# A change to a kernel

A Trainium2 kernel in raw Bass. Each change is traced through the code before it is run; then its result is given, and at the end why.

## The inputs

The reference program's inputs, by name, type and shape:

~~~text
x: float32 [3125, 256]
src: int32 [53125]
dst: int32 [53125]
edge_attr_3: float32 [53125, 3]
L0_gnn_W: float32 [256, 256]
L0_gnn_a_src: float32 [8, 32]
L0_gnn_a_dst: float32 [8, 32]
L0_gnn_edge_W: float32 [256, 3]
L0_gnn_edge_b: float32 [256]
L0_gnn_bias: float32 [256]
L1_gnn_W1l: float32 [256, 256]
L1_gnn_b1l: float32 [256]
L1_gnn_W1r: float32 [256, 256]
L1_gnn_W2l: float32 [256, 256]
L1_gnn_b2l: float32 [256]
L1_gnn_W2r: float32 [256, 256]
L1_gnn_W3l: float32 [256, 256]
L1_gnn_b3l: float32 [256]
L1_gnn_W3r: float32 [256, 256]
L2_gnn_W: float32 [256, 256]
L2_gnn_b: float32 [256]
L3_gnn_W0: float32 [256, 256]
L3_gnn_al0: float32 [4, 64]
L3_gnn_ar0: float32 [4, 64]
L3_gnn_b0: float32 [256]
L3_gnn_W1: float32 [256, 256]
L3_gnn_al1: float32 [4, 64]
L3_gnn_ar1: float32 [4, 64]
L3_gnn_b1: float32 [256]
~~~

## The kernel

This version passes the check below. Parts that the changes do not touch are left out, as marked.

~~~python
import concourse.bass as bass
from concourse import mybir
from contextlib import ExitStack
F32 = mybir.dt.float32
I32 = mybir.dt.int32
BF16 = mybir.dt.bfloat16
ALU = mybir.AluOpType
ACT = mybir.ActivationFunctionType
AX = mybir.AxisListType
N, E, D = 3125, 53125, 256
P = 128
FC = D // P
TILES = -(-E // P)
TILES += -TILES % 32
PAD_E = TILES * P
NPAD = -(-N // (5 * P)) * 5 * P
CW = 4 * P
CHUNKS = [(0, P)] + [(lo, CW) for lo in range(P, NPAD, CW)]
NCH = len(CHUNKS)
ROW_OF = [lo // P for lo, _ in CHUNKS]
ROWS = NPAD // P
WIDE = NPAD + P
BIG = 1.0e30
EPS = 1e-5
TW = D + 16
T = 8
NG = TILES // T
SLOTS = T + 1
LAYERS = [("gat_edge", 8, D + 16), ("sum", 0, D), ("sum", 0, D), ("sum", 0, D), ("sum", 0, D),
          ("gat", 4, D + 8), ("gat", 4, D + 8)]
NL = len(LAYERS)
ATT = [l for l in range(NL) if LAYERS[l][0] != "sum"]
LN_STAGES = [0, 3, 4, 6]
ROOT_STAGES = [0, 1, 2, 3]
# ... lines 35 to 44 stand in the diff
HEAD = D // 8 + 1
ASIDE = 16 * (4 + 3 * 4)
SUM_BUFS = 4
ROW_BUFS = [SUM_BUFS] * NL
PENS = 3 * P + 1
TQ = TILES // 4
PARTS = 3
# ... lines 52 to 55 left out
def gnn_program(nc, a, out, stop):
    last_stage = NL - 1 if stop is None else stop
    ctx = ExitStack()
    with ctx:
        def sb(name, shape, dt=F32):
            return ctx.enter_context(nc.sbuf_tensor(name, shape, dt))
        def sem(name):
            return ctx.enter_context(nc.semaphore(name))
        xT = sb("xT", [P, FC, NPAD])
        rT = sb("rT", [P, FC, NPAD])
        acc = sb("acc", [P, FC, WIDE])
        den = sb("den", [9, WIDE])
        inv = sb("inv", [9, 2, CW])
# ... lines 69 to 71 left out
        norm = sb("norm", [P, NPAD])
        w_table = [sb(f"w_table{s}", [P, FC, TW if s in (0, 5, 6) else D]) for s in range(NL)]
# ... lines 74 to 78 left out
        iota = sb("iota", [P, T * P])
        rank = sb("rank", [P, 1])
        ident16 = sb("ident16", [P, P], BF16)
        mean_w = sb("mean_w", [P, P])
# ... lines 83 to 86 left out
        head_col = {8: sb("head_col8", [P, FC, 8]), 4: sb("head_col4", [P, FC, 4])}
        deg_row = sb("deg_row", [9, P])
# ... lines 89 to 91 left out
        last = sb("last", [1, NG], I32)
        windows = sb("windows", [1, NG], I32)
        local = sb("local", [P, TILES])
        tile_at = sb("tile_at", [TQ, 4], I32)
        rows = sb("rows", [P, 4 * T * TW])
# ... lines 97 to 99 left out
        split = sb("split", [P, 2, 4, 4 * PARTS], BF16)
# ... lines 101 to 127 left out
        sum_hot = attr_all[:, :].rearrange("p (b t n) -> p b t n", b=2, t=T)
# ... lines 129 to 136 left out
        carry_row = sb("carry_row", [1, 2 * (8 * SLOTS + 1)])
        carry_th = sb("carry_th", [1, 2, 64])
# ... lines 139 to 156 stand in the diff
        sum_ps = [[ps[:, 2 + 2 * b + f, 0:P] for f in range(FC)] for b in range(2)]
        sums_ps = [ps[:, 2 + 2 * b:4 + 2 * b, 0:P] for b in range(2)]
# ... lines 159 to 174 left out
        tables = [nc.dram_tensor(f"table{l}", (NPAD, LAYERS[l][2]), F32, kind="Internal").ap() for l in range(NL)]
        scores = {l: nc.dram_tensor(f"scores{l}", (NPAD, 4 * PARTS), BF16, kind="Internal").ap() for l in (5, 6)}
# ... lines 177 to 181 left out
        loaded = sem("loaded")
        consts = sem("consts")
        built = sem("built")
# ... lines 185 to 201 left out
        split_ready = sem("split_ready")
# ... lines 203 to 208 left out
        tile_ready = sem("tile_ready")
# ... lines 210 to 234 left out
        inv_ready = sem("inv_ready")
        den_bc = sem("den_bc")
        v_ready = sem("v_ready")
        mean_ready = sem("mean_ready")
        c_ready = sem("c_ready")
# ... lines 240 to 242 left out
        rstd_ready = sem("rstd_ready")
        std_ready = sem("std_ready")
        to_act = sem("to_act")
        from_act = sem("from_act")
# ... lines 247 to 262 stand in the diff
            def enter(self, i, per):
                self.i, self.per, self.k = i, per, 0
# ... lines 265 to 272 left out
            def wait(self, at):
                self.eng.wait_ge(self.s, at)
# ... lines 275 to 280 left out
        def wait_alone(eng, s, value):
            eng.wait_ge(s, value)
            eng.sem_inc(passed, 1)
        def pair_loop(eng, step):
            for par in range(2):
                step(par, 0, par)
            with eng.Fori(1, NG // 2 - 1) as i:
                for par in range(2):
                    step(2 * i + par, i, par)
            for par in range(2):
                step(NG - 2 + par, NG // 2 - 1, par)
# ... lines 292 to 307 left out
        def row_banks(i, s, last):
            nk = CHUNKS[i][1] // P
            if s in ROOT_STAGES and not last:
                return [(6 + k // 2, range(k, min(k + 2, nk))) for k in range(0, nk, 2)]
            return [(4 + k, range(k, k + 1)) for k in range(nk)]
        def further_windows(eng, g, body):
            n = eng.value_load(windows[0:1, bass.ds(g, 1)], min_val=1, max_val=T)
            with eng.If(n > 1):
# ... lines 316 to 339 stand in the diff
            return rows[:, at:at + T * W].rearrange("p (t w) -> p t w", t=T)
        def rows_landed(eng, l, par, h):
            eng.wait_ge(src_landed[par], LANDED_BEFORE[l][par] + (h + 1) * 16 * T)
        def gat_loop(eng, step, chain=None, per=0):
# ... lines 344 to 365 left out
        def edge_pe(pe, l, turns, sum_turns):
            mm = nc.tensor.matmul
# ... lines 368 to 492 left out
        def sum_pe(pe, l, turns, sum_turns):
            mm = nc.tensor.matmul
            pe.wait_ge(row_out, ROWS * (l + 1))
            mean = l in MEAN_LAYERS
# ... lines 497 to 505 left out
                    ins = nc.tensor.transpose(sum_ps[par % 2][f], node_sums[:, par % 2, f * P:(f + 1) * P], ident[:, :])
                return ins
# ... lines 508 to 514 stand in the diff
                node_sums_of(par).then_inc(node_ready, 1)
# ... lines 516 to 528 left out
        def gat_pe(pe, l, turns, sum_turns):
            mm = nc.tensor.matmul
# ... lines 531 to 628 left out
        def node_pe(pe, s):
            mm = nc.tensor.matmul
            cb, rb = NCH * (s + 1), ROWS * (s + 1)
            last = s == last_stage
# ... lines 633 to 637 left out
            if s in LN_STAGES:
                lb = NCH * LN_STAGES.index(s)
            def source(i):
                lo, n = CHUNKS[i]
# ... lines 642 to 674 stand in the diff
                pe.wait_ge(sq_ready, lb + i + 1)
                if i > 0:
                    pe.wait_ge(st_ready, NCH * s + i)
                for k in range(n // P):
                    for f in range(FC):
                        ins = mm(ps[:, 2, k:k + 1], t[i % 2][:, f, k * P:(k + 1) * P], mean_w[:, 0:1],
                                 start=f == 0, stop=f == 1)
                ins.then_inc(var_ready, 1)
# ... lines 683 to 689 stand in the diff
                    pe.wait_ge(root_held, NCH * ROOT_STAGES.index(s) + i)
                wr = w_root[s + 1] if s < 3 else w_table[4]
                x = source(i)
                for f in range(FC):
# ... lines 694 to 704 stand in the diff
                        ins = table_row(x, k, ps[:, b, (k - held[0]) * D:(k - held[0]) * D + w])
                    ins.then_inc(row_ready, len(held))
            def table_row(x, k, into):
# ... lines 708 to 710 left out
                else:
                    for f in range(FC):
# ... lines 713 to 747 stand in the diff
            def hot(g, par, half):
                if half == 0:
                    if isinstance(g, int) and g == 0:
                        act.wait_ge(consts, CONSTS)
# ... lines 752 to 761 left out
            def encoded(m, q):
                at = 4 * m + q
                act.wait_ge(enc_ready, at + 1)
                if not (isinstance(at, int) and at < 2):
                    act.wait_ge(prod_ready, at - 1)
# ... lines 767 to 855 left out
        def sum_act(act, l):
            def step(g, h, par):
                act.wait_ge(windows_done, NG * l + g - 1)
                wait_alone(act, node_ready, NG * l + g + 1)
                if l == MEAN_LAYERS[0]:
                    nc.scalar.activation(mean_of[:, bass.ds(g, 1)], ps[:, 0, par:par + 1], ACT.Copy).then_inc(mean_held, 1)
# ... lines 862 to 865 left out
        def node_act(act, s):
            cb, rb = NCH * (s + 1), ROWS * (s + 1)
            last = s == last_stage
            w = D if last else LAYERS[s + 1][2]
            if s in LN_STAGES:
                lb = NCH * LN_STAGES.index(s)
            if s in FROM_ACT_STAGES:
                fb = NCH * FROM_ACT_STAGES.index(s)
# ... lines 874 to 902 stand in the diff
                    for f in range(FC):
                        if s < 3:
                            ins = nc.scalar.activation(acc[:, f, lo:lo + n], ps[:, 4 + f, 0:n], ACT.Identity,
                                                       bias=bias[:, s + 1, f:f + 1])
# ... lines 907 to 935 stand in the diff
            TH = T * H
# ... lines 937 to 939 left out
            def turned_hots(x, j, h):
                par, turn = pair_of(j, h)
                dve.wait_ge(high_landed[par], 16 * (turn + 1))
                V.tensor_scalar(edge_turned[:, par, :, :].rearrange("p t e -> p (t e)"), high_row[:, par, :], rank[:, 0:1],
                                None, ALU.is_equal).then_inc(edge_turned_ready, 1)
            def products(m, q):
                at = 4 * m + q
                dve.wait_ge(enc_copied, at + 1)
                dve.wait_ge(h_ready, at + 1)
                V.tensor_tensor(prod[:, q % 2, :, :], enc[:, q % 2, :, :], h_ps[:, :, H:TW], ALU.mult).then_inc(prod_ready, 1)
# ... lines 950 to 1094 left out
        def sum_dve(dve, l, turns, sum_turns):
            V = nc.vector
            node_reg = dve.alloc_register(f"node{l}")
            def make_onehot(g, k, w, par):
                return V.tensor_scalar(sum_hot[:, par % 2, k, :], iota[:, 0:P] if w is None else iota[:, bass.ds(w * P, P)],
                                       local[:, bass.ds(g * T + k, 1)], None, ALU.is_equal)
# ... lines 1101 to 1103 left out
            def add_group(g, par):
# ... lines 1105 to 1128 left out
                dve.sem_inc(windows_done, 1)
                dve.sem_inc(rows_free, 1)
            def hot_group(g, par):
# ... lines 1132 to 1145 stand in the diff
            V = nc.vector
            H = 4
# ... lines 1148 to 1152 left out
            def turned_hots(n, j, h):
                par, turn = pair_of(j, h)
                tables_landed(dve, l, par, turn)
                V.tensor_scalar(turned_hot[:, par, :, :].rearrange("p t e -> p (t e)"), high_row[:, par, :], rank[:, 0:1],
                                None, ALU.is_equal).then_inc(turned_hot_ready, 1)
            def edge_scores(n, b, h):
# ... lines 1159 to 1161 left out
                V.scalar_tensor_tensor(al3[:, 0:TH], al[:, 0:TH], 0.2, al[:, 0:TH], ALU.mult, ALU.max).then_inc(al_ready, 1)
# ... lines 1163 to 1262 left out
            ch.flat()
            gat_loop(dve, step, ch, GAT_STEPS)
# ... lines 1265 to 1271 stand in the diff
            if s in LN_STAGES:
                lb = NCH * LN_STAGES.index(s)
            if s in FROM_ACT_STAGES:
                fb = NCH * FROM_ACT_STAGES.index(s)
            def both(x):
                return x.unsqueeze(1).broadcast_to([P, FC, x.shape[-1]])
            def reciprocals(i):
                if s not in ATT or i >= NCH:
# ... lines 1280 to 1288 stand in the diff
                    dve.wait_ge(st_ready, NCH * s + i - 1)
                if s in DEN_STAGES:
                    dve.wait_ge(den_bc, NCH * DEN_STAGES.index(s) + i + 1)
                if s in ATT:
                    ch.then(V.tensor_tensor(x, acc[:, :, lo:lo + n], ps[:, 0:FC, 0:n], ALU.mult))
                    for f in range(FC):
                        ins = V.scalar_tensor_tensor(x[:, f, :], x[:, f, :], bias[:, s, f:f + 1],
                                                     (rT if s == 6 else xT)[:, f, lo:lo + n], ALU.add, ALU.add)
                    if s == 0:
                        ins.then_inc(v_ready, 1)
                    else:
# ... lines 1300 to 1306 stand in the diff
            def elu(i, into):
                n = CHUNKS[i][1]
                return V.scalar_tensor_tensor(into, t[i % 2][:, :, 0:n], -1.0, u[i % 2][:, :, 0:n], ALU.add, ALU.max)
            def residual(i):
                if s not in (4, 6):
                    return
                lo, n = CHUNKS[i]
                x, r = u[i % 2][:, :, 0:n], xT[:, :, lo:lo + n]
                dve.wait_ge(from_act, fb + i + 1)
                if s == 6:
                    ch.then(elu(i, x))
                V.tensor_tensor(x, t[i % 2][:, :, 0:n] if s == 4 else x, r, ALU.add).then_inc(v_ready, 1)
            def centred(i):
# ... lines 1320 to 1332 stand in the diff
            def normed(i):
                lo, n = CHUNKS[i]
                x = xT[:, :, lo:lo + n]
# ... lines 1336 to 1373 stand in the diff
                    if i >= 4:
                        dve.wait_ge(row_ready, rb + ROW_OF[i - 3])
                    V.tensor_scalar((u + t)[i % 4][:, :, 0:n], acc[:, :, lo:lo + n], 0.0, None, ALU.max).then_inc(st_ready, 1)
# ... lines 1377 to 1383 left out
        def _(sp):
            n_loads = [0]
# ... lines 1386 to 1392 stand in the diff
            load(last[:, :], a["last_row"])
# ... lines 1394 to 1411 stand in the diff
            sp.dma_start(pen_rows.rearrange("(p j) w -> p j w", j=4), pens_of_tile).then_inc(aside, 16)
            for j in range(2):
                sp.dma_start(pen_ends[j:j + 1, :].rearrange("o (p k) -> (o p) k", k=4), ends_of_tile[:, j, :]).then_inc(aside, 16)
            for k in range(PARTS):
                for j in range(PARTS):
                    at = 4 * (PARTS * k + j)
                    sp.dma_start(attr_parts[at:at + 4, :].rearrange("c (b n) -> (c b) n", n=ATTR), attr_part[:, k, :]).then_inc(aside, 16)
                sp.dma_start(w_edge_parts[k], w_edge_part[:, k, :]).then_inc(aside, 16)
            sp.wait_ge(aside, ASIDE)
            sp.dma_start(w_enc[:, :], w_edge_parts.rearrange("k c d -> (k c) d").unsqueeze(0).broadcast_to([PARTS, PARTS * 4, D])
                         ).then_inc(aside, 16)
            def high_of(x, par):
                sp.dma_start(high_row[:, par, :], in_tiles[bass.ds(x, 1), :].partition_broadcast(P)).then_inc(high_landed[par], 16)
            def edge_tables(x, h, par):
# ... lines 1426 to 1444 left out
                for j in range(2):
                    at = (2 * par + j) * 8 * SLOTS
# ... lines 1447 to 1449 left out
            for l in ATT:
# ... lines 1451 to 1453 left out
                def seg(g, h, par, l=l, H=H):
                    sp.wait_ge(seg_free, NG * ATT.index(l) + g + 1)
                    sp.dma_start(pens[0:T * H, par, :],
                                 pen_rows[bass.ds(g * T, T), :].unsqueeze(1).broadcast_to([T, H, PENS])).then_inc(seg_landed[par], 16)
                    for j in range(2):
                        at = (2 * par + j) * H * SLOTS
                        sp.dma_start(gat_pen_row[0:1, at:at + H * SLOTS].rearrange("o (h s) -> o h s", h=H)[:, :, 1 - j:SLOTS - j],
                                     pen_ends[j:j + 1, bass.ds(g * T, T)].unsqueeze(1)
                                     .broadcast_to([1, H, T])).then_inc(seg_landed[par], 16)
                    sp.dma_start(high_row[:, par, :], in_tiles[bass.ds(g, 1), :].partition_broadcast(P)).then_inc(seg_landed[par], 16)
# ... lines 1464 to 1474 stand in the diff
            one_left.then(nc.gpsimd.memset(ident[:, :], 0.0))
            one_left.then(nc.gpsimd.affine_select(out=ident[:, :], in_=ident[:, :], compare_op=ALU.not_equal, fill=1.0,
# ... lines 1477 to 1487 left out
            for H in (8, 4):
                band(head_of[H][:, :, :], [[P, FC], [1, P]], 0, -(D // H), D // H)
                band(head_col[H][:, :, :], [[P, FC], [-(D // H), H]], 0, 1, D // H)
# ... lines 1491 to 1504 stand in the diff
                    splitting.then(nc.gpsimd.tensor_copy(to[:, :, 4:8], rest[:, 0, :, :]))
                    splitting.then(nc.gpsimd.tensor_tensor(rest[:, 1, :, :], rest[:, 0, :, :], to[:, :, 4:8], ALU.subtract))
                    nc.gpsimd.tensor_copy(to[:, :, 8:12], rest[:, 1, :, :]).then_inc(split_ready, 1)
            for l in range(n_edge_layers):
# ... lines 1509 to 1515 stand in the diff
                            near_of_tile[:, j, :], None, scores[l].rearrange("n (w o) -> (n w) o", o=1),
                            bass.IndirectOffsetOnAxis(ap=tile_at[:, j:j + 1], axis=0)).then_inc(near_gathered, 16)
                for g in range(NG):
# ... lines 1519 to 1523 left out
                    for k in range(T):
                        pool.indirect_dma_start(
                            src_rows(l, par)[:, k, :], None, tables[l][:, :],
                            bass.IndirectOffsetOnAxis(ap=src_idx[:, g * T + k:g * T + k + 1], axis=0)
                            ).then_inc(src_landed[par], 16)
# ... lines 1529 to 1554 stand in the diff
                elif LAYERS[l][0] == "gat":
# ... lines 1556 to 1560 left out
        def _(dve):
            V = nc.vector
            ch = Steps(dve, dve_step)
            dve.sem_inc(added, 1)
            V.memset(mean_w[:, :], 1.0 / D)
            V.memset(eps[:, :], EPS)
# ... lines 1567 to 1575 stand in the diff
            ch.then(V.tensor_tensor(windows[:, :], last[:, :], base[0:1, :], ALU.subtract))
            ch.then(V.tensor_scalar(windows[:, :], windows[:, :], 7, None, ALU.arith_shift_right))
            ch.then(V.tensor_scalar(windows[:, :], windows[:, :], 1.0, None, ALU.add))
# ... lines 1579 to 1600 left out
            V.tensor_scalar(ends_of_tile, ends_of_tile, -BIG, None, ALU.mult)
            ch.then(V.tensor_scalar(pens_of_tile, pens_of_tile, -BIG, None, ALU.mult))
            for j in range(2):
# ... lines 1604 to 1625 stand in the diff
            V.memset(acc[:, :, :], 0.0)
            for l in range(n_edge_layers):
                dve.wait_ge(row_out, ROWS * (l + 1))
# ... lines 1629 to 1640 left out
def lay_out(x, src, dst, edge_attr_3, **w):
# ... lines 1642 to 1653 left out
    seg = np.stack([dst_p[t * P:t * P + P + 2] for t in range(TILES)])
# ... lines 1655 to 1689 left out
~~~

## The check

Each version is built for the chip and then run in the instruction-level simulator with its race detector on. The run must end, and the outputs must be finite and agree with the reference within bounds. A version can fail by a data race, a semaphore race, a deadlock, NaN or inf, wrong values, a read of memory that it has not written, or a refusal by the build. The simulator fills memory that was never written with NaN and refuses most reads of bytes that still belong to an earlier tile.

## Change 1, to the kernel above

~~~diff
--- before.py
+++ after.py
@@ -35,10 +35,12 @@
 MEAN_LAYERS = [1, 2, 3]
 DEN_STAGES = [0, 3, 5, 6]
 FROM_ACT_STAGES = [3, 4, 5, 6]
-LOADS = 27
+LOADS = 18
 LOADED = 16 * LOADS
 CONSTS = 4 + 3 * 5
-TABLE_SEM = [16 * NCH * (s + max(0, s - 5)) for s in range(NL + 1)]
+STORES = [[0, 0]]
+for _c in range(NCH * (NL + 1)):
+    STORES.append([v + (32 if _c // NCH in (5, 6) else 16) * (b == _c % 2) for b, v in enumerate(STORES[-1])])
 SEG_BEFORE = {0: 0, 5: 24 * NG, 6: 56 * NG}
 SEG_LOADS = {0: 48, 5: 64, 6: 64}
 ATTR = 4 * PAD_E // P
@@ -139,18 +141,22 @@
         rescale = sb("rescale", [8, 1])
         resc_f = [sb(f"resc_f{p}", [P, FC]) for p in range(2)]
         resc_h = [sb(f"resc_h{p}", [8, 1]) for p in range(2)]
-        part = [rows[:, i * FC * CW:(i + 1) * FC * CW].rearrange("p (f n) -> p f n", f=FC) for i in range(5)]
-        u, t = [part[0], part[2]], [part[1], part[3]]
-        diag = [part[4][:, 0, :], part[4][:, 1, :]]
+        part = [rows[:, i * FC * CW:(i + 1) * FC * CW].rearrange("p (f n) -> p f n", f=FC) for i in range(4)]
+        u, t = [part[0], part[1]], [part[2], part[3]]
         st = part[3]
+        diag = rows[:, 4 * FC * CW:4 * FC * CW + CW]
+        scaled_at = 4 * FC * CW + CW + 2 * 4 * D
+        scaled = [rows[:, scaled_at + b * FC * CW:scaled_at + (b + 1) * FC * CW].rearrange("p (f n) -> p f n", f=FC) for b in range(2)]
         inv_row = den[0:1, :]
+        def tb(w, b):
+            at = 4 * FC * CW + CW + b * 4 * w
+            return rows[:, at:at + 4 * w].rearrange("p (k w) -> p k w", k=4)
         dst_by_group = rT[0:NG, 0, 0:T * P].bitcast(I32)
         in_tile = rT[0:NG, 0, T * P:T * P + T * P // 2].bitcast(BF16)
         first_of_tile = rT[0:NG, 0, 2 * T * P + 16:2 * T * P + 24].bitcast(I32)
         seg_of_tile = rT[0:TQ, 1, 0:4 * (P + 2)].bitcast(I32).rearrange("p (j w) -> p j w", j=4)
         ends_of_tile = rT[0:TQ, 0, 2 * T * P:2 * T * P + 8].rearrange("p (j k) -> p j k", j=2)
         pens_of_tile = rT[0:TQ, 1, 640:640 + 4 * PENS].rearrange("p (j w) -> p j w", j=4)
-        tb = [rows[:, 5 * FC * CW + b * 4 * TW:5 * FC * CW + (b + 1) * 4 * TW].rearrange("p (k w) -> p k w", k=4) for b in range(2)]
         ps = ctx.enter_context(nc.psum_tensor("ps", [P, 8, 512], F32))
         h_ps = ps[:, 0:2, 0:TW]
         enc_ps = ps[:, 4, 0:2 * D].rearrange("p (t d) -> p t d", t=2)
@@ -247,16 +253,16 @@
         st_ready = sem("st_ready")
         root_ready = sem("root_ready")
         root_held = sem("root_held")
-        deg_held = sem("deg_held")
+        deg_held = [sem("deg_held0"), sem("deg_held1")]
         mean_held = sem("mean_held")
         inverse_ready = sem("inverse_ready")
         row_ready = sem("row_ready")
         row_out = sem("row_out")
-        table_written = sem("table_written")
-        tb_free = sem("tb_free")
+        stored = [sem("stored0"), sem("stored1")]
         passed = sem("passed")
         built_pe = sem("built_pe")
-        out_written = sem("out_written")
+        score_loaded = [sem("score_loaded0"), sem("score_loaded1")]
+        x_loaded = [sem(f"x_loaded{i}") for i in range(NCH)]
         class Steps:
             def __init__(self, eng, s):
                 self.eng, self.s, self.base, self.k, self.i, self.per = eng, s, 0, 0, 0, 0
@@ -316,24 +322,32 @@
                 with eng.Fori(1, n) as w:
                     body(w)
             eng.end_ifs()
+        def tables_stored(eng, c):
+            if c >= 0:
+                eng.wait_ge(stored[c % 2], STORES[c + 1][c % 2])
         def store_tables(sp, s):
             last = s == last_stage
+            def inverse_out(i):
+                if s == 0 and i < NCH:
+                    lo, n = CHUNKS[i]
+                    sp.wait_ge(inv_ready, i + 1)
+                    sp.dma_start(inv_row[:, lo:lo + n], inv[8:9, i % 2, 0:n]).then_inc(deg_held[i % 2], 16)
+            inverse_out(0)
+            inverse_out(1)
             for i, (lo, n) in enumerate(CHUNKS):
                 nk, b = n // P, (NCH * (s + 1) + i) % 2
+                inverse_out(i + 2)
                 sp.wait_ge(row_out, ROWS * (s + 1) + lo // P + nk)
-                if last:
-                    sp.dma_start(out[lo:lo + n, :].rearrange("(k p) w -> p k w", p=P), tb[b][:, 0:nk, 0:D]).then_inc(out_written, 16)
-                    sp.wait_ge(out_written, 16 * i + 16)
-                else:
-                    w = LAYERS[s + 1][2]
-                    sp.dma_start(tables[s + 1][lo:lo + n, :].rearrange("(k p) w -> p k w", p=P),
-                                 tb[b][:, 0:nk, 0:w]).then_inc(table_written, 16)
-                    if s + 1 in scores:
-                        sp.wait_ge(split_ready, NCH * (s - 4) + i + 1)
-                        sp.dma_start(scores[s + 1][lo:lo + n, :].rearrange("(k p) w -> p k w", p=P),
-                                     split[:, b, 0:nk, :]).then_inc(table_written, 16)
-                    sp.wait_ge(table_written, TABLE_SEM[s + 1] + (TABLE_SEM[s + 2] - TABLE_SEM[s + 1]) // NCH * (i + 1))
-                sp.sem_inc(tb_free, 1)
+                w = D if last else LAYERS[s + 1][2]
+                to = out if last else tables[s + 1]
+                sp.dma_start(to[lo:lo + n, :].rearrange("(k p) w -> p k w", p=P), tb(w, b)[:, 0:nk, :]).then_inc(stored[b], 16)
+                if not last and s + 1 in scores:
+                    sp.wait_ge(split_ready, NCH * (s - 4) + i + 1)
+                    sp.dma_start(scores[s + 1][lo:lo + n, :].rearrange("(k p) w -> p k w", p=P),
+                                 split[:, b, 0:nk, :]).then_inc(stored[b], 16)
+            if last:
+                for c in (NCH * (s + 2) - 2, NCH * (s + 2) - 1):
+                    tables_stored(sp, c)
         def src_rows(l, par):
             kind, _, W = LAYERS[l]
             at = par * T * (W if kind == "sum" else TW)
@@ -508,7 +522,7 @@
             def sum_group(g, h, par):
                 rows_landed(pe, l, par, h)
                 pe.wait_ge(windows_done, NG * l + g - 1)
-                pe.wait_ge(tile_ready, TILES * (l - 1) + (g + 1) * T)
+                pe.wait_ge(tile_ready, NG * (l - 1) + g + 1)
                 if l == MEAN_LAYERS[0]:
                     pe.wait_ge(inverse_ready, g + 1)
                     turned_inverse(ps[:, 0, par:par + 1], inverse_row[par % 2])
@@ -642,33 +656,29 @@
                 if s in (1, 2):
                     return (u + t)[i % 4][:, :, 0:n]
                 if s == 3 and not last:
-                    return t[i % 2][:, :, 0:n]
+                    return scaled[i % 2][:, :, 0:n]
                 return (rT if s == 5 else xT)[:, :, lo:lo + n]
             def factors(i):
+                if s not in DEN_STAGES or i >= NCH:
+                    return
                 lo, n = CHUNKS[i]
-                if s in ATT:
+                if i > 0 and s == 0:
+                    pe.wait_ge(v_ready, lb + i)
+                elif i > 0:
+                    pe.wait_ge(to_act, NCH * FROM_ACT_STAGES.index(s) + i)
+                if s == 3:
+                    ins = mm(ps[:, 0, 0:n], deg_row[:, :], den[0:9, lo:lo + n], start=True, stop=True)
+                else:
                     H = LAYERS[s][1]
                     pe.wait_ge(inv_ready, NCH * ATT.index(s) + i + 1)
-                    if i > 0 and s in LN_STAGES:
-                        pe.wait_ge(c_ready, lb + i)
-                    elif i > 0:
-                        pe.wait_ge(to_act, NCH * FROM_ACT_STAGES.index(s) + i)
                     for f in range(FC):
                         ins = mm(ps[:, f, 0:n], head_of[H][:, f, :], inv[0:H, i % 2, 0:n], start=True, stop=True)
-                if s == 0:
-                    if i > 0:
-                        pe.wait_ge(deg_held, i)
-                    ins = mm(ps[:, 3, 0:n], deg_row[:, :], inv[:, i % 2, 0:n], start=True, stop=True)
-                if s == 3:
-                    if i > 0:
-                        pe.wait_ge(to_act, NCH * FROM_ACT_STAGES.index(s) + i)
-                    ins = mm(ps[:, 3, 0:n], deg_row[:, :], den[0:9, lo:lo + n], start=True, stop=True)
                 ins.then_inc(den_bc, 1)
             def mean(i):
                 n = CHUNKS[i][1]
                 pe.wait_ge(v_ready, lb + i + 1)
                 for f in range(FC):
-                    ins = mm(ps[:, 0, 0:n], mean_w[:, :], u[i % 2][:, f, 0:n], start=f == 0, stop=f == 1)
+                    ins = mm(ps[:, 3, 0:n], mean_w[:, :], u[i % 2][:, f, 0:n], start=f == 0, stop=f == 1)
                 ins.then_inc(mean_ready, 1)
             def variance(i):
                 n = CHUNKS[i][1]
@@ -683,7 +693,7 @@
             def spread_rstd(i):
                 n = CHUNKS[i][1]
                 pe.wait_ge(diag_ready, lb + i + 1)
-                mm(ps[:, 2, 0:n], mean_w[:, :], diag[i % 2][:, 0:n], start=True, stop=True).then_inc(rstd_ready, 1)
+                mm(ps[:, 2, 0:n], mean_w[:, :], diag[:, 0:n], start=True, stop=True).then_inc(rstd_ready, 1)
             def roots(i):
                 n = CHUNKS[i][1]
                 if i > 0:
@@ -694,11 +704,9 @@
                     for k in range(FC):
                         ins = mm(ps[:, 4 + f, 0:n], wr[:, k, f * P:(f + 1) * P], x[:, k, :], start=k == 0, stop=k == 1)
                 ins.then_inc(root_ready, 1)
-            def table_rows(i, ks):
+            def table_rows(i):
                 x = source(i)
                 for b, held in row_banks(i, s, last):
-                    if held[0] not in ks:
-                        continue
                     if i > 0:
                         pe.wait_ge(row_out, rb + min(ROW_OF[i], ROW_OF[i - 1] + held[-1] + 1))
                     for k in held:
@@ -713,35 +721,31 @@
                         ins = mm(into, x[:, f, k * P:(k + 1) * P], w_table[s + 1][:, f, 0:w],
                                  start=f == 0, stop=f == 1)
                 return ins
+            factors(0)
             if s in LN_STAGES:
                 for x in range(NCH + 2):
-                    if x < NCH and s in DEN_STAGES:
-                        factors(x)
                     if 0 <= x - 1 < NCH:
                         variance(x - 1)
+                    factors(x + 1)
+                    if x < NCH:
+                        mean(x)
+                    if 0 <= x - 1 < NCH:
+                        spread_rstd(x - 1)
                     if x >= 2:
                         pe.wait_ge(st_ready, NCH * s + x - 1)
                         if root:
                             roots(x - 2)
-                    if x < NCH:
-                        mean(x)
-                    if x >= 2:
-                        table_rows(x - 2, (0, 1))
-                    if 0 <= x - 1 < NCH:
-                        spread_rstd(x - 1)
-                    if x >= 2:
-                        table_rows(x - 2, (2, 3))
+                        table_rows(x - 2)
             else:
-                if s == 5:
-                    factors(0)
                 for i in range(NCH):
-                    if s == 5 and i + 1 < NCH:
-                        factors(i + 1)
+                    factors(i + 1)
                     if s >= 0:
                         pe.wait_ge(st_ready, NCH * s + i + 1)
+                    else:
+                        pe.wait_ge(x_loaded[i], 16)
                     if root:
                         roots(i)
-                    table_rows(i, range(4))
+                    table_rows(i)
         def edge_act(act, l):
             H = 8
             TH = T * H
@@ -874,29 +878,25 @@
             def squares(i):
                 n = CHUNKS[i][1]
                 act.wait_ge(c_ready, lb + i + 1)
-                if s == 3 and i > 1:
-                    act.wait_ge(row_ready, rb + ROW_OF[i - 1])
                 nc.scalar.activation(t[i % 2][:, :, 0:n], u[i % 2][:, :, 0:n], ACT.Square).then_inc(sq_ready, 1)
             def stds(i):
                 nk = CHUNKS[i][1] // P
                 act.wait_ge(var_ready, lb + i + 1)
                 nc.scalar.activation(std[:, i % 2, 0:nk], ps[:, 2, 0:nk], ACT.Sqrt, bias=eps[:, :]).then_inc(std_ready, 1)
             def middle(i):
+                if s not in FROM_ACT_STAGES or i >= NCH:
+                    return
                 lo, n = CHUNKS[i]
-                if s == 0:
-                    act.wait_ge(den_bc, i + 1)
-                    nc.scalar.activation(inv_row[:, lo:lo + n], ps[0:1, 3, 0:n], ACT.Copy).then_inc(deg_held, 1)
-                if s in FROM_ACT_STAGES:
-                    act.wait_ge(to_act, fb + i + 1)
+                act.wait_ge(to_act, fb + i + 1)
                 if s == 3:
-                    nc.scalar.activation(norm[:, lo:lo + n], norm[:, lo:lo + n], ACT.Sqrt).then_inc(from_act, 1)
+                    ins = nc.scalar.activation(norm[:, lo:lo + n], norm[:, lo:lo + n], ACT.Sqrt)
                 if s == 4:
                     for f in range(FC):
                         ins = nc.scalar.activation(t[i % 2][:, f, 0:n], u[i % 2][:, f, 0:n], ACT.Relu, bias=bias[:, 4, f:f + 1])
-                    ins.then_inc(from_act, 1)
                 if s in (5, 6):
-                    nc.scalar.activation(t[i % 2][:, :, 0:n], t[i % 2][:, :, 0:n], ACT.Exp).then_inc(from_act, 1)
-            def outward(i):
+                    ins = nc.scalar.activation(t[i % 2][:, :, 0:n], t[i % 2][:, :, 0:n], ACT.Exp)
+                ins.then_inc(from_act, 1)
+            def roots_out(i):
                 lo, n = CHUNKS[i]
                 if s in ROOT_STAGES and not last:
                     act.wait_ge(root_ready, NCH * ROOT_STAGES.index(s) + i + 1)
@@ -907,29 +907,35 @@
                         else:
                             ins = nc.scalar.activation(acc[:, f, lo:lo + n], ps[:, 4 + f, 0:n], ACT.Copy)
                     ins.then_inc(root_held, 1)
-                act.wait_ge(tb_free, cb + i + 1)
-                for b, held in row_banks(i, s, last):
+            def rows_out(i, half):
+                banks = row_banks(i, s, last)
+                cut = (len(banks) + 1) // 2
+                if half == 0:
+                    tables_stored(act, cb + i - 2)
+                for b, held in banks[:cut] if half == 0 else banks[cut:]:
                     act.wait_ge(row_ready, rb + ROW_OF[i] + held[-1] + 1)
-                    nc.scalar.activation(tb[(cb + i) % 2][:, held[0]:held[-1] + 1, 0:w],
+                    nc.scalar.activation(tb(w, (cb + i) % 2)[:, held[0]:held[-1] + 1, :],
                                          ps[:, b, 0:len(held) * w].rearrange("p (k w) -> p k w", k=len(held)),
                                          ACT.Copy).then_inc(row_out, len(held))
+            middle(0)
             if s in LN_STAGES:
                 for x in range(NCH + 2):
                     if 0 <= x - 1 < NCH:
-                        squares(x - 1)
+                        stds(x - 1)
                     if x < NCH:
-                        middle(x)
-                    if 0 <= x - 1 < NCH:
-                        stds(x - 1)
+                        squares(x)
                     if x >= 2:
-                        outward(x - 2)
+                        roots_out(x - 2)
+                        rows_out(x - 2, 0)
+                    middle(x + 1)
+                    if x >= 2:
+                        rows_out(x - 2, 1)
             else:
-                if s == 5:
-                    middle(0)
                 for i in range(NCH):
-                    if s == 5 and i + 1 < NCH:
-                        middle(i + 1)
-                    outward(i)
+                    roots_out(i)
+                    rows_out(i, 0)
+                    middle(i + 1)
+                    rows_out(i, 1)
         def edge_dve(dve, l, ch, turns, sum_turns):
             V = nc.vector
             H = 8
@@ -1132,14 +1138,15 @@
                 if l == MEAN_LAYERS[0]:
                     node = V.value_load(base[0:1, bass.ds(g, 1)], min_val=0, max_val=N)
                     V.tensor_copy(inverse_row[par % 2], inv_row[:, bass.ds(node, P)]).then_inc(inverse_ready, 1)
-                for k in range(T):
-                    make_onehot(g, k, None, par).then_inc(tile_ready, 1)
+                V.tensor_tensor(sum_hot[:, par % 2, :, :], iota[:, 0:P].unsqueeze(1).broadcast_to([P, T, P]),
+                                local[:, bass.ds(g * T, T)].unsqueeze(2).broadcast_to([P, T, P]), ALU.is_equal).then_inc(tile_ready, 1)
             def step(g, h, par):
                 if not is_last(g):
                     hot_group(g + 1, par + 1)
                 add_group(g, par)
             if l in MEAN_LAYERS:
-                dve.wait_ge(deg_held, NCH)
+                for b in range(2):
+                    dve.wait_ge(deg_held[b], 16 * ((NCH + 1 - b) // 2))
             hot_group(0, 0)
             sum_loop(dve, step)
         def gat_dve(dve, l, ch, turns, sum_turns):
@@ -1265,7 +1272,7 @@
             add_group(NG - 1, 1)
         def node_dve(dve, s, ch):
             V = nc.vector
-            cb, rb = NCH * (s + 1), ROWS * (s + 1)
+            rb = ROWS * (s + 1)
             last = s == last_stage
             dve.wait_ge(added, NG * (s + 1) + 1)
             rows_of = slice(0, 9 if s == 0 else LAYERS[s][1])
@@ -1280,9 +1287,13 @@
                     return
                 lo, n = CHUNKS[i]
                 x = inv[rows_of, i % 2, 0:n]
+                if s == 0 and i > 1:
+                    dve.wait_ge(deg_held[i % 2], 16 * (i // 2))
                 ch.then(V.tensor_scalar(x, den[rows_of, lo:lo + n], floor[rows_of, :] if s == 0 else 1e-30, None, ALU.max))
                 V.reciprocal(x, x).then_inc(inv_ready, 1)
             def inputs(i):
+                if i >= NCH:
+                    return
                 lo, n = CHUNKS[i]
                 x = u[i % 2][:, :, 0:n]
                 if i > 1:
@@ -1300,7 +1311,7 @@
                         ch.then(ins)
                         V.tensor_scalar(t[i % 2][:, :, 0:n], x, 0.0, None, ALU.min).then_inc(to_act, 1)
                 elif s == 3:
-                    V.tensor_scalar(norm[:, lo:lo + n], ps[:, 3, 0:n], 1.0, None, ALU.add).then_inc(to_act, 1)
+                    V.tensor_scalar(norm[:, lo:lo + n], ps[:, 0, 0:n], 1.0, None, ALU.add).then_inc(to_act, 1)
                     V.tensor_tensor(x, acc[:, :, lo:lo + n], xT[:, :, lo:lo + n], ALU.add).then_inc(v_ready, 1)
                 else:
                     V.tensor_tensor(x, acc[:, :, lo:lo + n], both(norm[:, lo:lo + n]), ALU.mult).then_inc(to_act, 1)
@@ -1320,13 +1331,13 @@
                 n = CHUNKS[i][1]
                 x = u[i % 2][:, :, 0:n]
                 dve.wait_ge(mean_ready, lb + i + 1)
-                V.tensor_tensor(x, x, both(ps[:, 0, 0:n]), ALU.subtract).then_inc(c_ready, 1)
+                V.tensor_tensor(x, x, both(ps[:, 3, 0:n]), ALU.subtract).then_inc(c_ready, 1)
             def diagonals(i):
                 n = CHUNKS[i][1]
                 nk = n // P
                 dve.wait_ge(std_ready, lb + i + 1)
                 ch.then(V.reciprocal(std[:, i % 2, 4:4 + nk], std[:, i % 2, 0:nk]))
-                V.scalar_tensor_tensor(diag[i % 2][:, 0:n].rearrange("p (k n) -> p k n", k=nk),
+                V.scalar_tensor_tensor(diag[:, 0:n].rearrange("p (k n) -> p k n", k=nk),
                                        ident[:, :].unsqueeze(1).broadcast_to([P, nk, P]), float(D),
                                        std[:, i % 2, 4:4 + nk].unsqueeze(2).broadcast_to([P, nk, P]),
                                        ALU.mult, ALU.mult).then_inc(diag_ready, 1)
@@ -1336,38 +1347,39 @@
                 dve.wait_ge(rstd_ready, lb + i + 1)
                 ins = V.tensor_tensor(x, u[i % 2][:, :, 0:n], both(ps[:, 2, 0:n]), ALU.mult)
                 if s == 3 and not last:
+                    if i > 1:
+                        dve.wait_ge(row_ready, rb + ROW_OF[i - 1])
                     ch.then(ins)
-                    ins = V.tensor_tensor(t[i % 2][:, :, 0:n], x, both(norm[:, lo:lo + n]), ALU.mult)
+                    ins = V.tensor_tensor(scaled[i % 2][:, :, 0:n], x, both(norm[:, lo:lo + n]), ALU.mult)
                 ins.then_inc(st_ready, 1)
             def inverse_root(i):
                 if s == 3:
                     lo, n = CHUNKS[i]
                     dve.wait_ge(from_act, fb + i + 1)
                     ch.then(V.reciprocal(norm[:, lo:lo + n], norm[:, lo:lo + n]))
-            if s in ATT:
+            if s in ATT + [3, 4]:
                 reciprocals(0)
+                inputs(0)
                 reciprocals(1)
             if s in LN_STAGES:
                 for x in range(NCH + 1):
                     if x < NCH:
-                        inputs(x)
+                        residual(x)
                     if x >= 1:
                         diagonals(x - 1)
                     if x < NCH:
-                        residual(x)
                         centred(x)
                     if x >= 1:
                         normed(x - 1)
+                    inputs(x + 1)
                     if x < NCH:
                         inverse_root(x)
-                        reciprocals(x + 2)
+                    reciprocals(x + 2)
             elif s == 5:
-                inputs(0)
                 for i, (lo, n) in enumerate(CHUNKS):
-                    if i + 1 < NCH:
-                        inputs(i + 1)
                     dve.wait_ge(from_act, fb + i + 1)
                     elu(i, rT[:, :, lo:lo + n]).then_inc(st_ready, 1)
+                    inputs(i + 1)
                     reciprocals(i + 2)
             else:
                 for i, (lo, n) in enumerate(CHUNKS):
@@ -1386,7 +1398,15 @@
             def load(dst, src):
                 n_loads[0] += 1
                 sp.dma_start(dst, src).then_inc(loaded, 16)
-            load(xT[:, :, :], a["xT"].rearrange("(f p) n -> p f n", p=P))
+            for n, s in enumerate((0, 5, 6)):
+                sp.dma_start(part[n][:, :, 0:D], a[f"w_out{s}"].rearrange("(k p) i -> p k i", p=P)).then_inc(score_loaded[min(n, 1)], 16)
+                sp.dma_start(part[n][:, 0, D:D + 4], a[f"score_cols{s}"]).then_inc(score_loaded[min(n, 1)], 16)
+                if s == 0:
+                    for k in range(FC):
+                        sp.dma_start(w_table[0][:, k, 8:TW].rearrange("p (h d) -> p h d", h=8)[:, :, 1:HEAD],
+                                     a["w_table0"][k * P:(k + 1) * P, :].rearrange("p (h d) -> p h d", h=8)).then_inc(score_loaded[0], 16)
+            for i, (lo, n) in enumerate(CHUNKS):
+                sp.dma_start(xT[:, :, lo:lo + n], a["xT"][:, lo:lo + n].rearrange("(f p) n -> p f n", p=P)).then_inc(x_loaded[i], 16)
             load(src_idx[:, :], a["src_idx"])
             load(dst_idx[:, :], a["dst_idx"])
             load(base[:, :], a["base_row"].partition_broadcast(P))
@@ -1394,18 +1414,12 @@
             load(dst_by_group, a["dst_groups"])
             load(seg_of_tile, a["dst_seg"].rearrange("(p j) w -> p j w", j=4))
             load(bias[:, :, :], a["biases"].rearrange("p (l f) -> p l f", f=FC))
-            for k in range(FC):
-                load(w_table[0][:, k, 8:TW].rearrange("p (h d) -> p h d", h=8)[:, :, 1:HEAD],
-                     a["w_table0"][k * P:(k + 1) * P, :].rearrange("p (h d) -> p h d", h=8))
             for s in range(1, NL):
                 load(w_table[s][:, :, 0:D], a[f"w_table{s}"].rearrange("(k p) o -> p k o", p=P))
             for s in w_root:
                 load(w_root[s], a[f"w_root{s}"].rearrange("(k p) o -> p k o", p=P))
             load(w_edge_rest, a["w_edge"])
             load(attr_rest, a["attrT"].rearrange("c (b n) -> (c b) n", n=ATTR))
-            for n, s in enumerate((0, 5, 6)):
-                load(part[n][:, :, 0:D], a[f"w_out{s}"].rearrange("(k p) i -> p k i", p=P))
-                load(part[n][:, 0, D:D + 4], a[f"score_cols{s}"])
             assert n_loads[0] * 16 == LOADED, n_loads
             sp.wait_ge(tables_ready, 1)
             sp.dma_start(in_tiles[:, :], in_tile).then_inc(aside, 16)
@@ -1464,11 +1478,17 @@
                 if l == 0:
                     store_tables(sp, -1)
                     pair_loop(sp, edge_tables)
-                    for s in range(0, min(4, last_stage) + 1):
+                    for s in range(0, min(3, last_stage) + 1):
                         store_tables(sp, s)
                 else:
-                    pair_loop(sp, seg)
-                    store_tables(sp, l)
+                    seg(0, 0, 0)
+                    seg(1, 0, 1)
+                    store_tables(sp, l - 1)
+                    with sp.Fori(1, NG // 2) as i:
+                        for par in range(2):
+                            seg(2 * i + par, i, par)
+            if last_stage >= 4:
+                store_tables(sp, last_stage)
         @block.gpsimd
         def _(pool):
             one_left = Steps(pool, consts)
@@ -1491,14 +1511,13 @@
             band(deg_row[:, :], [[0, P]], -8, 1, 1)
             assert one_left.k == CONSTS
             pool.sem_inc(seg_free, 2)
-            pool.sem_inc(tb_free, 2)
             pool.wait_ge(loaded, LOADED)
             splitting = Steps(pool, split_step)
             def split_scores(l):
                 for i, (lo, n) in enumerate(CHUNKS):
                     nk, b = n // P, (NCH * l + i) % 2
                     wait_alone(pool, row_out, ROWS * l + lo // P + nk)
-                    er = tb[b][:, 0:nk, D + 4:D + 8]
+                    er = tb(D + 8, b)[:, 0:nk, D + 4:D + 8]
                     to, rest = split[:, b, 0:nk, :], left[:, :, 0:nk, :]
                     splitting.then(nc.gpsimd.tensor_copy(to[:, :, 0:4], er))
                     splitting.then(nc.gpsimd.tensor_tensor(rest[:, 0, :, :], er, to[:, :, 0:4], ALU.subtract))
@@ -1509,7 +1528,8 @@
                 kind = LAYERS[l][0]
                 if kind == "gat":
                     split_scores(l)
-                pool.wait_ge(table_written, TABLE_SEM[l + 1])
+                for c in (NCH * (l + 1) - 2, NCH * (l + 1) - 1):
+                    tables_stored(pool, c)
                 if kind == "gat":
                     for j in range(4):
                         pool.indirect_dma_start(
@@ -1529,26 +1549,35 @@
         @block.tensor
         def _(pe):
             mm = nc.tensor.matmul
-            pe.wait_ge(loaded, LOADED)
             pe.wait_ge(consts, CONSTS)
+            def score_weights(n, cols, m):
+                for k in range(FC):
+                    ins = mm(ps[:, m, 0:cols] if n == 0 else ps[:, 1 + n, m * cols:(m + 1) * cols],
+                             part[n][:, k, m * P:(m + 1) * P], st[:, k, n * 16:n * 16 + cols], start=k == 0, stop=k == 1)
+                return ins
+            pe.wait_ge(score_loaded[0], 64)
             pe.wait_ge(built, 1)
-            for n, (s, cols) in enumerate(((0, 16), (5, 8), (6, 8))):
+            for m in range(FC):
+                ins = score_weights(0, 16, m)
+            ins.then_inc(built_pe, 1)
+            pe.wait_ge(score_loaded[1], 64)
+            pe.wait_ge(built, 2)
+            for n in (1, 2):
                 for m in range(FC):
-                    for k in range(FC):
-                        ins = mm(ps[:, 3 * m + n, 0:cols], part[n][:, k, m * P:(m + 1) * P],
-                                 st[:, k, n * 16:n * 16 + cols], start=k == 0, stop=k == 1)
+                    ins = score_weights(n, 8, m)
             ins.then_inc(built_pe, 1)
-            pe.wait_ge(built, 2)
+            pe.wait_ge(built, 3)
             turns, sum_turns = Turns(pe, "pe_turns"), Turns(pe, "pe_sum_turns")
             node_pe(pe, -1)
+            pe.wait_ge(loaded, LOADED)
+            pe.wait_ge(built, 4)
             for l in range(n_edge_layers):
                 {"gat": gat_pe, "sum": sum_pe, "gat_edge": edge_pe}[LAYERS[l][0]](pe, l, turns, sum_turns)
                 node_pe(pe, l)
         @block.scalar
         def _(act):
+            node_act(act, -1)
             act.wait_ge(loaded, LOADED)
-            act.wait_ge(built, 2)
-            node_act(act, -1)
             for l in range(n_edge_layers):
                 if LAYERS[l][0] == "gat_edge":
                     edge_act(act, l)
@@ -1567,9 +1596,29 @@
             V.memset(unit[:, :], 1.0)
             V.memset(one[:, :], 1.0)
             V.memset(den[:, :], 0.0)
-            V.memset(st[:, :, 0:48], 0.0)
+            dve.wait_ge(consts, CONSTS)
+            def score_columns(n, H):
+                for j in range(2):
+                    for k in range(FC):
+                        ins = V.tensor_scalar(st[:, k, 16 * n + j * H:16 * n + (j + 1) * H], head_col[H][:, k, :],
+                                              part[n][:, 0, D + 2 * j + k:D + 2 * j + k + 1], None, ALU.mult)
+                return ins
+            dve.wait_ge(score_loaded[0], 64)
+            score_columns(0, 8).then_inc(built, 1)
+            dve.wait_ge(score_loaded[1], 64)
+            score_columns(1, 4)
+            score_columns(2, 4).then_inc(built, 1)
+            dve.wait_ge(built_pe, 1)
+            for m in range(FC):
+                V.tensor_copy(w_table[0][:, m, 0:8], ps[:, m, 0:8])
+                ins = V.tensor_copy(w_table[0][:, m, 8:TW].rearrange("p (h d) -> p h d", h=8)[:, :, 0:1], ps[:, m, 8:16].unsqueeze(2))
+            ins.then_inc(built, 1)
             dve.wait_ge(loaded, LOADED)
-            dve.wait_ge(consts, CONSTS)
+            dve.wait_ge(built_pe, 2)
+            for n in (1, 2):
+                for m in range(FC):
+                    ins = V.tensor_copy(w_table[4 + n][:, m, D:D + 8], ps[:, 1 + n, 8 * m:8 * m + 8])
+            ins.then_inc(built, 1)
             V.tensor_scalar(floor[:, :], deg_row[:, 0:1], 1e-10, None, ALU.max)
             by_group = lambda x: x[:, :].rearrange("p (g t) -> p g t", t=T)
             V.tensor_tensor(by_group(local), by_group(dst_idx), base[:, :].unsqueeze(2).broadcast_to([P, NG, T]), ALU.subtract)
@@ -1604,22 +1653,6 @@
                 ch.then(V.tensor_copy(perm[0:32, j, :, 1 - j:SLOTS - j], ident[0:32, 0:32].rearrange("p (t h) -> p h t", t=T)))
                 ch.then(V.tensor_copy(edge_perm[0:64, j, :, 1 - j:SLOTS - j], ident[0:64, 0:64].rearrange("p (t h) -> p h t", t=T)))
             dve.sem_inc(tables_ready, 1)
-            for n, H in enumerate((8, 4, 4)):
-                for j in range(2):
-                    for k in range(FC):
-                        ins = V.tensor_scalar(st[:, k, 16 * n + j * H:16 * n + (j + 1) * H], head_col[H][:, k, :],
-                                              part[n][:, 0, D + 2 * j + k:D + 2 * j + k + 1], None, ALU.mult)
-            ins.then_inc(built, 1)
-            dve.wait_ge(built_pe, 1)
-            for n, (s, cols) in enumerate(((0, 16), (5, 8), (6, 8))):
-                for m in range(FC):
-                    if s == 0:
-                        V.tensor_copy(w_table[0][:, m, 0:8], ps[:, 3 * m, 0:8])
-                        ins = V.tensor_copy(w_table[0][:, m, 8:TW].rearrange("p (h d) -> p h d", h=8)[:, :, 0:1],
-                                            ps[:, 3 * m, 8:16].unsqueeze(2))
-                    else:
-                        ins = V.tensor_copy(w_table[s][:, m, D:D + cols], ps[:, 3 * m + n, 0:cols])
-            ins.then_inc(built, 1)
             turns, sum_turns = Turns(dve, "dve_turns"), Turns(dve, "dve_sum_turns")
             ch.flat()
             dve.wait_ge(aside, ASIDE)
~~~

### Trace

1. Hunks in order.
- Constants: `LOADS = 18`; `STORES` replaces `TABLE_SEM`.
- Views of `rows`: `u`, `t`, `diag`, `scaled`, `tb(w, b)`.
- Semaphores: `deg_held` pair, `stored` pair, `score_loaded`, `x_loaded`; `tb_free`, `table_written` and `out_written` go.
- `store_tables`: `inverse_out`, no wait after each store.
- `sum_pe` and `hot_group`: one `tile_ready` per group.
- `node_pe`: stage 3 factors move to bank 0, mean to bank 3, new loop order.
- `node_act` and `node_dve`: new order, `squares` loses a wait, `scaled` replaces `t`.
- SP: split loads, `seg` for g=0,1 ahead of the previous stage's stores.
- Pool, PE, ACT, DVE set-up: `built` counts 1 to 4, table -1 starts early.

2. Sizes. NPAD=3200, NCH=7 (one chunk of 128, six of 512), ROWS=25, TILES=416, NG=52, TW=272. `rows` holds 4·8·272=8704 elements. Parts take 0..4096, `diag` 4096..4608. `tb(272)` ends at 4608+2176=6784; `scaled` spans 6656..8704, exactly the end. Does `tb` hit `scaled`? `scaled` lives in stage 3, where w=256 and `tb` ends at 6656. No overlap there.

3. Load counts. Removed from `loaded`: xT 1, w_table0 2, parts 6, so 27-9=18. `score_loaded[0]` gets w_out0, score_cols0 and two w_table0 pieces, 64. `score_loaded[1]` gets four DMAs, 64. Both waits ask the full total, which is what the Trainium skill says proves landing.

4. Set-up chain. DVE: columns of 0 give `built` 1, columns of 5 and 6 give 2. Does dropping `V.memset(st...)` expose unwritten bytes? Written columns are 0..16, 16..24, 32..40; PE reads `st[:, k, n * 16:n * 16 + cols]`, the same sets. `head_col` is behind `dve.wait_ge(consts, CONSTS)`. PE writes banks 0 and 1 (n=0), then banks 2 and 3; DVE copies 0 and 1 meanwhile, in separate banks. In banks 2 and 3 group m=0 is complete when m=1 starts; a start clears bits, not data, says the Trainium skill's PSUM page.

5. PE enters `node_pe(pe, -1)` at `built` 3, before DVE reads banks 2 and 3 (after `loaded`). Collision? `row_banks` for s=-1 gives 4+k, so banks 4..7; `factors` returns. The xT columns are covered by `pe.wait_ge(x_loaded[i], 16)`. Layers start after `built` 4, covering w_table 5 and 6. ACT enters without a wait, but only copies after `row_ready`. Set-up scratch aliasing `rows` would stand in lines left out.

6. `stored`. Stage s chunk i has c=7(s+1)+i, b=c%2. STORES adds 32 for c//7 in (5,6), matching the extra score stores at s=4,5. Can two chunks of one parity be in flight on one semaphore? Rows of c follow `tables_stored(act, cb + i - 2)`, so c-2 has fully landed, `split` included. For c=0,1 there is no wait; c=2 asks 16. Pool waits for c=7(l+1)-2 and -1, both parities. Last stage: c=54, 55, and STORES has 57 entries. A new stage with another w follows a layer whose gathers waited for every store, so shifted `tb` slots meet no old DMA.

7. `deg_held`. SP copies `inv[8:9, i % 2, 0:n]`; formerly `deg_row` selected the same row 8. DVE rewrites the slot for i=2 after `deg_held[0]` >= 16, for i=6 after 48 (chunks 0,2,4). Final waits are 64 and 48 for 4 and 3 chunks. The target `den[0:1]` columns were read by the `ALU.max` instruction ahead of the reciprocal that raised `inv_ready`. PE's read of slot x ended before `reciprocals(x + 2)`, because `inputs(x + 1)` waited `den_bc`. Stuck SP? `inverse_out(i + 2)` needs DVE trip i, which needs ACT trip i, which needs store i-4; stores to i-1 are already issued.

8. Normalised stages, PE trip x. `factors(x + 1)` rewrites banks 0 and 1 after `v_ready` or `to_act` of x, raised after `inputs(x)` read them; at s=3 the `norm` instruction that reads bank 0 raises `to_act`. `mean(x)` rewrites bank 3: was it read by `centred(x - 1)`? `variance(x - 1)` on PE waited `sq_ready`, which follows `c_ready`. Bank 2: `variance` waits `st_ready` of the chunk before, `spread_rstd` follows ACT's read through std and diag. The single `diag` is rewritten after `normed(x - 2)` waited `rstd_ready`.

9. Progress. Trip 0: DVE has done `inputs(0)` and `reciprocals(1)`, so `factors(1)` passes; `residual(0)` has `middle(0)` ahead of ACT's loop. Middle trip 3 at s=6: `residual(3)` needs `middle(3)`, at the end of ACT trip 2 after `rows_out(0, 0)`. That needs PE trip 2, which needs `st_ready` of chunk 0 and `spread_rstd(1)`, both on DVE trips 1 and 2. `inputs(3)` of DVE trip 2 needs `factors(3)` of PE trip 2. No cycle. Tail x=7 and 8: the `i >= NCH` guards end the lookahead. Stage 5: `factors(i + 1)` needs `inputs(i)`, done in the previous DVE trip; PE's last banks need `rows_out(i - 1, 1)`, behind `middle(i)`, also available.

10. Buffers. `squares(i)` lost its stage 3 wait on `row_ready`; its reader moved to `scaled`, and `normed` now waits `ROW_OF[i - 1]`, chunk i-2's rows. `t[i%2]` held squares of i-2, and ACT's `stds` waited `var_ready` for them. DVE's s=6 write of `t` at `inputs(x + 1)` follows `std_ready` of x-1. In stages 1 and 2 `(u + t)[i % 4]` remains four distinct parts.

11. One-hot group. `[P, T, P]` broadcasts of iota and local in one SBUF `tensor_tensor` give what eight scalar compares gave; both inputs start at partition 0. `tile_ready` reaches 52 per layer and PE asks `NG * (l - 1) + g + 1`. Any other user of the count would be in lines left out.

12. Early `seg`. Layer 5: seg 0 and 1 ask `seg_free` 53 and 54; 2 plus layer 0's 52 gives 54. Layer 6 asks 105 and 106, the full count after layer 5. Then `store_tables(sp, l - 1)` and `sp.Fori(1, NG // 2)` cover g=2..51; stage 6 is stored last. Does the early write hit live data of layer 4? The printed alias ties `sum_hot` to `attr_all`; the allocation of `pens`, `high_row` and `gat_pen_row` is in lines left out. Every printed line permits it.

13. Weighing. No count, bank or slot disagrees in the printed code. The riskiest new access is the unthrottled reuse of `tb` by ACT, closed by `tables_stored(act, cb + i - 2)`; the early `seg` writes and early table -1 carry the remaining doubt, through unseen aliases. The forecast is that the version passes.

Verdict before the run: it passes the check (chance of passing: 77 in 100).

### Result

The version passed the check. It also gave the right result on a Trainium2 chip.

## Why change 1 passed

A near version failed with a semaphore race:

~~~text
SemaphoreRace: DVE (I-30277) waits for semaphore $177 deg_held >= 16, which can be met by SP (I-1016) (incremented it to 16) and also by SP (I-1018) (incremented it to 32): on hardware the wait may pass after either.
~~~

From that version to this one:

~~~diff
--- before.py
+++ after.py
@@ -254,5 +254,5 @@
         root_ready = sem("root_ready")
         root_held = sem("root_held")
-        deg_held = sem("deg_held")
+        deg_held = [sem("deg_held0"), sem("deg_held1")]
         mean_held = sem("mean_held")
         inverse_ready = sem("inverse_ready")
@@ -332,5 +332,5 @@
                     lo, n = CHUNKS[i]
                     sp.wait_ge(inv_ready, i + 1)
-                    sp.dma_start(inv_row[:, lo:lo + n], inv[8:9, i % 2, 0:n]).then_inc(deg_held, 16)
+                    sp.dma_start(inv_row[:, lo:lo + n], inv[8:9, i % 2, 0:n]).then_inc(deg_held[i % 2], 16)
             inverse_out(0)
             inverse_out(1)
@@ -1146,5 +1146,6 @@
                 add_group(g, par)
             if l in MEAN_LAYERS:
-                dve.wait_ge(deg_held, 16 * NCH)
+                for b in range(2):
+                    dve.wait_ge(deg_held[b], 16 * ((NCH + 1 - b) // 2))
             hot_group(0, 0)
             sum_loop(dve, step)
@@ -1288,5 +1289,5 @@
                 x = inv[rows_of, i % 2, 0:n]
                 if s == 0 and i > 1:
-                    dve.wait_ge(deg_held, 16 * (i - 1))
+                    dve.wait_ge(deg_held[i % 2], 16 * (i // 2))
                 ch.then(V.tensor_scalar(x, den[rows_of, lo:lo + n], floor[rows_of, :] if s == 0 else 1e-30, None, ALU.max))
                 V.reciprocal(x, x).then_inc(inv_ready, 1)
~~~

The riskiest place is the reuse of `inv`: `reciprocals(i)` rewrites slot `i % 2` while an SP copy of row 8 of that slot may still be reading it.

In the near version both copies raised one semaphore. `inverse_out(0)` and `inverse_out(1)` can be in flight together, and DVE waited `16 * (i - 1)`, which is 16 at i=2. Either copy could bring it to 16. The message names this: DVE (I-30277) can be released by SP (I-1016) or SP (I-1018), so the copy of chunk 1 could release the overwrite of chunk 0's slot.

Now each copy raises `deg_held[i % 2]`, and at i=2 DVE waits for `deg_held[0]` at 16. Chunk 2's copy needs `sp.wait_ge(inv_ready, i + 1)`, raised only by a reciprocal behind that wait. So each semaphore has one copy in flight. The later waits follow the same pattern: 48 at i=6, then 64 and 48 in `sum_dve`.

The message sets the checker's rule. The Trainium skill's DMA page gives the chip's: completion is not FIFO per issuing engine, and each in-flight slot needs its own semaphore. The old kernel also had one `deg_held`, but ACT alone raised it, by 1, from compute instructions. The near version's effect on a chip was not run.

The trace in hindsight. The forecast was right. Step 7 comes nearest to the decider: its recounts hold, namely 16 at i=2, 48 at i=6 for chunks 0, 2 and 4, and totals of 64 and 48.

Step 7 never asks whether two copies on one semaphore could meet the same wait. Step 6 asks that of `stored` and closes it with `tables_stored(act, cb + i - 2)`. The missing closure for `deg_held` is that chunk i's copy waits for `inv_ready`, raised behind DVE's wait.

In step 12's "2 plus layer 0's 52" the 2 is printed, as `pool.sem_inc(seg_free, 2)`, but the 52 rests on increments in left-out lines. It and step 5 leave aliases open; the pass and the right chip result show no visible harm from them in those runs.

To carry over. When a copy moves from a compute engine to DMAs that may be in flight together, check that each wait guarding slot reuse cannot be met without that slot's own DMA: one semaphore per slot is enough, when the next DMA's increment on it is ordered after that wait or after the increments that the wait counted.
